# Two-layer graph neural network with edge attention, messages and row normalisation

A Trainium2 kernel in raw Bass, and a series of changes to it. Each change is traced through the code, then its result is given.

The kernel works through the edges as K = 453 items of up to 512 edges each, taken by destination block of 128 nodes for the first layer and the records, and by source block for the sums. Each stage opens its tensors and semaphores in an `ExitStack` and gives each engine that it uses its own stream in a `Block`. `setup_stage` builds the node table, counts the edges per block and derives where each item starts; the following stages weight and accumulate messages with mask matmuls, normalise and project, scatter edge records, sum them per node, and normalise and store. The loads, gathers and scatters of items run through `ahead` over six buffer slots, while their compute runs through `skewed`, whose steps overlap neighbouring items. Semaphores order the reuse of each slot, mostly with thresholds computed from the item number, and each DMA of a load adds 16 to its slot's semaphore.

## The kernel

This version passes the check below. Parts that the changes do not touch are left out, as marked.

~~~python
import concourse.bass as bass
from concourse import mybir
from contextlib import ExitStack
N = 6250
D = 128
E = 206250
FE = 64
P = 128
NB = (N + P - 1) // P
NBP = NB + 1
NP = NBP * P
PAD_NODE = NB * P
CH = 4
IT = CH * P
IT_BITS = IT.bit_length() - 1
EC = -(-(E + IT) // (P * 16)) * 16
EP = EC * P
SLOTS = 6
DEPTH = 3
K = -(-(E // IT + NB - DEPTH) // SLOTS) * SLOTS + DEPTH
KC = K + 2 * SLOTS
TW = D + 3
SW = D + 2
RW = D + 1
PARTS = 3
LAST = N - (NB - 1) * P
EARLY = 2
NG = 7
HG = 3
SKIP = float(1 << 22)
SLOPE = 0.2
EPS = 1e-5
LEAST = -1e30
MOST = 1e38
DST, SRC = 0, 1
assert K >= E // IT + NB and EP - IT >= E and K % SLOTS == DEPTH and KC <= 512 and IT == 1 << IT_BITS
f32, bf16, i32 = mybir.dt.float32, mybir.dt.bfloat16, mybir.dt.int32
ALU, ACT, AX = mybir.AluOpType, mybir.ActivationFunctionType, mybir.AxisListType
class Shared:
    pass
def at_least(eng, s, n):
    if not isinstance(n, int) or n > 0:
        eng.wait_ge(s, n)
def after(i, c, each):
    return i * each + each * (c // SLOTS + 1)
LOOPS = (K - DEPTH) // SLOTS
def skewed(eng, step):
    for c in range(DEPTH):
        step(0, c)
    with eng.Fori(0, LOOPS) as i:
        for c in range(DEPTH, DEPTH + SLOTS):
            step(i, c)
    for c in range(DEPTH, 2 * DEPTH):
        step(LOOPS, c)
def ahead(eng, work):
    for c in range(SLOTS):
        work(0, c)
    with eng.Fori(0, LOOPS - 1) as i:
        for c in range(SLOTS, 2 * SLOTS):
            work(i, c)
    for c in range(SLOTS, SLOTS + DEPTH):
        work(LOOPS - 1, c)
def item(i, c):
    return not isinstance(i, int) or 0 <= i * SLOTS + c < K
def setup_stage(nc, g, xn, xt, w, wt, a2, wm, wr, bm, br, src_h, dst_h):
    with ExitStack() as ctx:
        def sb(name, shape, dt=f32):
            return ctx.enter_context(nc.sbuf_tensor(name, shape, dt))
        def sem(name):
            return ctx.enter_context(nc.semaphore(name))
        HW = D + 2
        xts = sb("xt_sb", [P, NBP, P])
        w_sb = sb("w0_sb", [P, D])
        a_sb = sb("a_sb", [P, 2])
        wx = sb("wx", [P, HW])
        ids = sb("ids", [P, 2, EC], i32)
        hii = sb("hii", [P, 2, EC], i32)
        his = sb("his", [P, 2, EC], bf16)
        here = sb("here", [P, 2, EC], bf16)
        er_rest = sb("er_rest", [P, 2, NBP])
        elp = sb("elp", [P, NBP, 2])
        c128 = sb("c128", [P, P])
        cnt = sb("cnt", [P, 2, NBP])
        tot = sb("tot", [P, 2, NBP])
        run = sb("run", [P, 2, NBP])
        toti = sb("toti", [P, 2, NBP], i32)
        nit = sb("nit", [P, 2, NBP])
        itend = sb("itend", [P, 2, NBP])
        dlt = sb("dlt", [P, 2, NBP])
        junk = sb("junk", [P, NBP])
        col = sb("col", [P, 4])
        past = sb("past", [P, 2, KC])
        e0f = sb("e0f", [1, 2, KC])
        has = sb("has", [1, KC])
        low = sb("low", [P, 4])
        padrec = sb("padrec", [P, CH, RW])
        ps = [ctx.enter_context(nc.psum_tensor(f"ps_s{i}", [P, 512], f32)) for i in range(8)]
        s_ld, s_edge, s_tab, s_pad = (sem(f"su_{n}") for n in ("load", "edges", "table_stored", "pad_stored"))
        s_const, s_id, s_wx, s_wxc, s_h, s_hc, s_one, s_fix = (
            sem(f"su_{n}") for n in ("const", "ident", "wx", "wx_copied", "h", "h_copied", "one", "table_made"))
        s_low, s_lowt, s_lowm, s_lowb = (sem(f"su_{n}") for n in ("low", "low_turned", "low_least", "low_spread"))
        s_cnt, s_tot, s_col, s_it, s_itc, s_chain, s_padv = (
            sem(f"su_{n}") for n in ("counted", "totals", "columns", "items", "items_copied", "chain", "pad_made"))
        block = ctx.enter_context(nc.Block())
        groups = -(-NBP // HG)
        @block.sync
        def _(sp):
            sp.dma_start(ids[:, 0, :], dst_h.rearrange("(p c) -> p c", p=P)).then_inc(s_edge, 16)
            for to, of in ((w_sb[:, :], w), (wx[:, 0:D], wt), (a_sb[:, :], a2),
                           (xts[:, :, :], xt.rearrange("p (b n) -> p b n", n=P)),
                           (g.x[:, :, :], xn.rearrange("(b p) d -> p b d", p=P)),
                           (g.wmr[:, 0:D], wm[0:D, :]), (g.wm2[:, :], wm[D:D + FE, :]), (g.wmr[:, D:2 * D], wr),
                           (g.brow[:, 0, :], bm), (g.brow[:, 1, :], br)):
                sp.dma_start(to, of).then_inc(s_ld, 16)
            sp.dma_start(ids[:, 1, :], src_h.rearrange("(p c) -> p c", p=P)).then_inc(s_edge, 16)
            sp.wait_ge(s_fix, 1)
            sp.dma_start(g.table_d.rearrange("(b p) w -> p b w", p=P), g.table[:, :, :]).then_inc(s_tab, 16)
            sp.wait_ge(s_padv, 2)
            sp.dma_start(g.rec_d[E:E + IT, :].rearrange("(p j) w -> p j w", p=P), padrec[:, :, :]).then_inc(s_pad, 16)
            sp.wait_ge(s_tab, 16)
            sp.wait_ge(s_pad, 16)
            sp.wait_ge(s_ld, 160)
        @block.gpsimd
        def _(pool):
            pool.iota(g.iota[:, :], pattern=[[1, 512]], base=0, channel_multiplier=0, allow_small_or_imprecise_dtypes=True).then_inc(s_const, 1)
            pool.memset(g.ones[:, :], 1.0).then_inc(s_const, 1)
            pool.memset(g.onesb[:, :], 1.0).then_inc(s_const, 1)
            pool.iota(g.part[:, :], pattern=[[0, 1]], base=0, channel_multiplier=1, allow_small_or_imprecise_dtypes=True).then_inc(s_const, 1)
            pool.memset(c128[:, :], float(P)).then_inc(s_const, 1)
            pool.memset(cnt[:, :, NB:NBP], 0.0).then_inc(s_const, 1)
            pool.memset(g.ident[:, :], 0.0).then_inc(s_id, 1)
            pool.memset(g.tri[:, :], 0.0).then_inc(s_id, 1)
            pool.wait_ge(s_id, 2)
            pool.affine_select(out=g.ident[:, :], in_=g.ident[:, :], compare_op=ALU.not_equal, fill=1.0,
                               base=0, pattern=[[-1, P]], channel_multiplier=1).then_inc(s_id, 1)
            pool.affine_select(out=g.tri[:, :], in_=g.tri[:, :], compare_op=ALU.is_ge, fill=1.0,
                               base=0, pattern=[[-1, P]], channel_multiplier=1).then_inc(s_id, 1)
            pool.memset(padrec[:, :, 0:RW - 1], 0.0).then_inc(s_padv, 1)
            pool.memset(padrec[:, :, RW - 1:RW], float(PAD_NODE)).then_inc(s_padv, 1)
            pool.memset(g.acc[:, :, :], 0.0).then_inc(s_const, 1)
            pool.memset(g.erm[:, :, 1:2], LEAST).then_inc(s_const, 1)
            pool.memset(g.erm_parts[:, :, :, 1], 0.0).then_inc(s_const, 1)
            pool.wait_ge(s_id, 3)
            pool.tensor_copy(g.identb[:, :], g.ident[:, :]).then_inc(s_const, 1)
            pool.wait_ge(s_const, 1)
            pool.tensor_copy(g.iotab[:, :], g.iota[:, 0:P]).then_inc(s_const, 1)
        @block.scalar
        def _(act):
            act.wait_ge(s_wx, 1)
            nc.scalar.activation(wx[:, D:HW], ps[7][:, 0:2], ACT.Copy).then_inc(s_wxc, 1)
            for i in range(groups):
                nb = min(HG, NBP - HG * i)
                act.wait_ge(s_h, i + 1)
                nc.scalar.activation(g.table[:, HG * i:HG * i + nb, 0:HW],
                                     ps[i % 4][:, 0:nb * HW].rearrange("p (b w) -> p b w", w=HW), ACT.Copy).then_inc(s_hc, 1)
        @block.tensor
        def _(pe):
            pe.wait_ge(s_ld, 160)
            nc.tensor.matmul(ps[7][:, 0:2], w_sb[:, :], a_sb[:, :], start=True, stop=True).then_inc(s_wx, 1)
            pe.wait_ge(s_wxc, 1)
            for i in range(groups):
                at_least(pe, s_hc, i - 3)
                for n in range(min(HG, NBP - HG * i)):
                    h = nc.tensor.matmul(ps[i % 4][:, n * HW:(n + 1) * HW], xts[:, HG * i + n, :], wx[:, :], start=True, stop=True)
                h.then_inc(s_h, 1)
            pe.wait_ge(s_low, 1)
            pe.wait_ge(s_id, 4)
            pe.wait_ge(s_const, 3)
            nc.tensor.matmul(ps[6][0:1, 0:P], low[:, 0:1], g.ident[:, :], start=True, stop=True).then_inc(s_lowt, 1)
            pe.wait_ge(s_lowm, 1)
            nc.tensor.matmul(ps[6][:, P:P + 1], g.ones[0:1, :], low[0:1, 1:2], start=True, stop=True).then_inc(s_lowb, 1)
            pe.wait_ge(s_cnt, 1)
            nc.tensor.matmul(ps[4][:, 0:2 * NBP], g.ones[:, :], cnt[:, :, :].rearrange("p a b -> p (a b)"), start=True, stop=True).then_inc(s_tot, 1)
            for a in range(2):
                pe.wait_ge(s_col, 1)
                at_least(pe, s_itc, a)
                nc.tensor.matmul(ps[0][:, 0:KC], c128[0:NB, :], past[0:NB, a, :], start=True, stop=True)
                nc.tensor.matmul(ps[1][0:1, 0:KC], col[0:NB, 2 * a + 1:2 * a + 2], past[0:NB, a, :], start=True, stop=True).then_inc(s_it, 1)
        @block.vector
        def _(dve):
            chain = [0]
            def link(ins):
                chain[0] += 1
                ins.then_inc(s_chain, 1)
                dve.wait_ge(s_chain, chain[0])
            dve.wait_ge(s_hc, groups)
            nc.vector.tensor_reduce(low[:, 0:1], g.table[:, :, D], axis=AX.X, op=ALU.min).then_inc(s_low, 1)
# ... lines 188 to 193 left out
            link(nc.vector.tensor_copy(his[:, 0, :], hii[:, 0, :]))
            dve.wait_ge(s_lowb, 1)
            link(nc.vector.tensor_copy(g.elmin[:, :], ps[6][:, P:P + 1]))
            link(nc.vector.tensor_scalar(g.ermin[:, :, :], g.erm[:, :, 0:1], g.elmin[:, 0:1], None, ALU.add))
            for h in range(PARTS):
                link(nc.vector.tensor_copy(g.erm_parts[:, :, h, 0], (g.erm[:, :, 0], er_rest[:, 0, :], er_rest[:, 1, :])[h]))
                if h + 1 < PARTS:
                    link(nc.vector.tensor_tensor(er_rest[:, h, :], (g.erm[:, :, 0], er_rest[:, 0, :])[h], g.erm_parts[:, :, h, 0], ALU.subtract))
            link(nc.vector.tensor_scalar(elp[:, :, 0], g.table[:, :, D], g.elmin[:, 0:1], None, ALU.subtract))
            parts = g.table[:, :, SW:TW].bitcast(bf16)
            link(nc.vector.tensor_copy(parts[:, :, 0], elp[:, :, 0]))
            link(nc.vector.tensor_tensor(elp[:, :, 1], elp[:, :, 0], parts[:, :, 0], ALU.subtract))
            dve.wait_ge(s_one, 1)
            nc.vector.tensor_copy(parts[:, :, 1], elp[:, :, 1]).then_inc(s_fix, 1)
            dve.wait_ge(s_edge, 32)
            link(nc.vector.tensor_scalar(hii[:, 1, :], ids[:, 1, :], 7, None, ALU.arith_shift_right))
            link(nc.vector.tensor_copy(his[:, 1, :], hii[:, 1, :]))
            dve.wait_ge(s_const, 11)
            with dve.Fori(0, NB) as b:
                for a in range(2):
                    dve.wait_ge(s_chain, b * 2 + chain[0] + a - 1)
                    nc.vector.tensor_scalar(here[:, a, :], his[:, a, :], g.iota[:, bass.ds(b, 1)], 0.0, ALU.is_equal, ALU.add,
                                            accum_out=cnt[:, a, bass.ds(b, 1)]).then_inc(s_chain, 1)
            chain[0] += 2 * NB
            dve.wait_ge(s_chain, chain[0])
            nc.vector.tensor_copy(low[:, 2:3], cnt[:, 0, 0:1]).then_inc(s_cnt, 1)
            dve.wait_ge(s_tot, 1)
            link(nc.vector.tensor_copy(tot[:, :, :].rearrange("p a b -> p (a b)"), ps[4][:, 0:2 * NBP]))
            link(nc.vector.tensor_scalar(toti[:, :, :], tot[:, :, :], float(IT - 1), None, ALU.add))
            link(nc.vector.tensor_scalar(toti[:, :, :], toti[:, :, :], IT_BITS, None, ALU.arith_shift_right))
            link(nc.vector.tensor_copy(nit[:, :, :], toti[:, :, :]))
            for a in range(2):
                link(nc.vector.tensor_tensor_scan(itend[:, a, :], g.ones[:, 0:NBP], nit[:, a, :], 0.0, ALU.mult, ALU.add))
            link(nc.vector.tensor_tensor_scan(run[:, SRC, :], g.ones[:, 0:NBP], tot[:, SRC, :], 0.0, ALU.mult, ALU.add))
            link(nc.vector.tensor_tensor(g.base[:, :], run[:, SRC, :], tot[:, SRC, :], ALU.subtract))
            link(nc.vector.scalar_tensor_tensor(dlt[:, :, :], nit[:, :, :], -float(IT), tot[:, :, :], ALU.mult, ALU.add))
            for a in range(2):
                for i, t in enumerate((itend, dlt)):
                    link(nc.vector.scalar_tensor_tensor(junk[:, :], t[:, a, :], 1.0, g.ident[:, 0:NBP], ALU.mult, ALU.mult,
                                                        accum_out=col[:, 2 * a + i:2 * a + i + 1]))
                link(nc.vector.tensor_scalar(past[:, a, :], g.iota[:, 0:KC], col[:, 2 * a:2 * a + 1], None, ALU.is_ge))
            nc.vector.tensor_copy(low[:, 3:4], col[:, 0:1]).then_inc(s_col, 1)
            for a, cap in ((DST, EP - IT), (SRC, E)):
                dve.wait_ge(s_it, a + 1)
                link(nc.vector.tensor_copy(g.b128[:, a, :], ps[0][:, 0:KC]))
                if a == DST:
                    link(nc.vector.tensor_scalar(g.nid[:, :], g.b128[:, DST, :], g.part[:, 0:1], None, ALU.add))
                link(nc.vector.tensor_scalar(g.bt[:, a, :], g.b128[0:1, a, :], 1.0 / P, None, ALU.mult))
                link(nc.vector.scalar_tensor_tensor(e0f[:, a, :], g.iota[0:1, 0:KC], float(IT), ps[1][0:1, 0:KC], ALU.mult, ALU.add))
                nc.vector.tensor_scalar(g.e0t[:, a, :], e0f[:, a, :], float(cap), None, ALU.min).then_inc(s_itc, 1)
                if a == DST:
                    link(nc.vector.tensor_scalar(e0f[:, a, :], e0f[:, a, :], float(E), None, ALU.min))
# ... lines 246 to 255 left out
def first_layer_stage(nc, g, meta_h):
    with ExitStack() as ctx:
        def sb(name, shape, dt=f32):
            return ctx.enter_context(nc.sbuf_tensor(name, shape, dt))
        def sem(name):
            return ctx.enter_context(nc.semaphore(name))
        def bank(name, dt=f32):
            return ctx.enter_context(nc.psum_tensor(name, [P, CH * P], dt))
# ... lines 264 to 281 left out
         s_q, s_p, s_wgt, s_out, s_fade, s_acc, s_pass, s_apart, s_m1, s_m2, s_blank) = (
            sem(f"l1_{n}") for n in ("rel", "hot", "turned", "hot_t", "spread", "max", "sum", "leaky", "m",
                                     "grown", "kept", "picked", "z", "lz", "q", "p", "wgt", "out", "fade", "acc", "pass",
                                     "apart", "m1", "m2", "blank"))
        block = ctx.enter_context(nc.Block())
        @block.sync
        def _(sp):
            def load(i, c):
                s, k = c % SLOTS, i * SLOTS + c
                e0 = sp.value_load(g.e0t[0:1, DST, bass.ds(k, 1)], min_val=0, max_val=EP - IT)
                at_least(sp, s_rel, k - SLOTS + 1)
                at_least(sp, s_out, k - SLOTS + 1)
                sp.dma_start(meta[:, s, :, :], meta_h[bass.ds(e0, IT), :].rearrange("(j p) w -> p j w", p=P)).then_inc(meta_in[s], 16)
            ahead(sp, load)
            load(LOOPS - 1, SLOTS + DEPTH)
        @block.gpsimd
        def _(pool):
            def gather(i, c):
                s, k = c % SLOTS, i * SLOTS + c
                filled = pool.value_load(g.filled[0:1, bass.ds(k, 1)], min_val=0, max_val=CH)
                pool.wait_ge(meta_in[s], after(i, c, 16))
                at_least(pool, s_out, k - SLOTS + 1)
                pool.sem_inc(s_pass, 1)
                for j in range(CH):
                    with pool.If(filled > j):
                        pool.indirect_dma_start(out=rows[:, s, j, :], out_offset=None, in_=g.table_d,
                                                in_offset=bass.IndirectOffsetOnAxis(ap=meta[:, s, j, 0:1], axis=0)).then_inc(gathered[s], 16)
            nc.gpsimd.memset(rows[:, :, :, :], 0.0).then_inc(s_blank, 1)
            pool.wait_ge(s_blank, 1)
            ahead(pool, gather)
        @block.scalar
        def _(act):
            def mark(i, c):
                k = i * SLOTS + c
                act.wait_ge(s_rel, k + 1)
                at_least(act, s_hot, k)
                for j in range(CH):
                    apart_j = nc.scalar.activation(apart[:, j, :], g.iotab[:, :], ACT.Abs, bias=rel[:, c % 2, j:j + 1])
                apart_j.then_inc(s_apart, 1)
                act.wait_ge(s_apart, k + 1)
                at_least(act, s_wgt, k - 2)
                at_least(act, s_turned, k - 2)
                nc.scalar.activation(hot[:, c % DEPTH, :, :], apart[:, :, :], ACT.Relu, scale=-1.0, bias=1.0).then_inc(s_hot, 1)
            def step(i, c):
                k = i * SLOTS + c
                if isinstance(k, int) and k == 0:
                    mark(i, c)
                if item(i, c - 2):
                    act.wait_ge(s_q, k - 1)
                    at_least(act, s_wgt, k - 3)
                    nc.scalar.activation(sc[:, c % 2, 3, :], sc[:, c % 2, 2, :], ACT.Exp).then_inc(s_p, 1)
                if item(i, c):
                    act.wait_ge(s_turned, k + 1)
                    at_least(act, s_picked, k - 1)
                    at_least(act, s_max, k - 1)
                    nc.scalar.activation(hot_t[:, c % 2, :], ps_t[c % 2][:, :], ACT.Copy).then_inc(s_hot_t, 1)
                if item(i, c - 1):
                    act.wait_ge(s_grown, k)
                    at_least(act, s_acc, k - 3)
                    nc.scalar.activation(fade[:, (c - 1) % DEPTH, :], mx[:, (c - 1) % 2, 4:5], ACT.Exp, scale=-1.0).then_inc(s_fade, 1)
                if item(i, c + 1):
                    mark(i, c + 1)
            skewed(act, step)
        @block.tensor
        def _(pe):
            def step(i, c):
                k = i * SLOTS + c
                u, v = c % 2, (c - 1) % 2
# ... lines 350 to 356 left out
                if item(i, c):
                    pe.wait_ge(gathered[c % SLOTS], pe.value_load(g.moved[0:1, bass.ds(k, 1)], min_val=16, max_val=16 * CH * KC))
                    at_least(pe, s_max, k - 1)
                    for j in range(CH):
# ... lines 361 to 382 left out
        def _(dve):
            loaded = {}
            def block_of(i, c):
                if not item(i, c):
                    return None
                if (id(i), c) not in loaded:
                    loaded[id(i), c] = load_block(i, c)
                return loaded[id(i), c]
            def load_block(i, c):
                return bass.ds(dve.value_load(g.bt[0:1, DST, bass.ds(i * SLOTS + c, 1)], min_val=0, max_val=NB), 1)
            def within(i, c):
                k = i * SLOTS + c
                dve.wait_ge(meta_in[c % SLOTS], after(i, c, 16))
                nc.vector.tensor_scalar(rel[:, c % 2, :], meta[:, c % SLOTS, :, 1], -1.0, g.b128[:, DST, bass.ds(k, 1)], ALU.mult, ALU.add).then_inc(s_rel, 1)
            def step(i, c):
                k = i * SLOTS + c
                u, v = c % 2, (c - 1) % 2
# ... lines 400 to 415 left out
                if one:
                    dve.wait_ge(s_max, k)
                    nc.vector.tensor_tensor(mx[:, v, 1:2], mx[:, v, 0:1], g.ermin[:, b1, 0], ALU.add).then_inc(s_sum, 1)
                if two:
                    dve.wait_ge(s_z, k - 1)
                    nc.vector.scalar_tensor_tensor(sc[:, u, 1, :], sc[:, u, 0, :], SLOPE, sc[:, u, 0, :], ALU.mult, ALU.max).then_inc(s_lz, 1)
                if one:
                    dve.wait_ge(s_sum, k)
                    nc.vector.scalar_tensor_tensor(mx[:, v, 2:3], mx[:, v, 1:2], SLOPE, mx[:, v, 1:2], ALU.mult, ALU.max).then_inc(s_leaky, 1)
                if two:
                    dve.wait_ge(s_lz, k - 1)
                    nc.vector.tensor_tensor(sc[:, u, 2, :], sc[:, u, 1, :], er_m[:, :, 1], ALU.subtract).then_inc(s_q, 1)
                if one:
                    dve.wait_ge(s_leaky, k)
# ... lines 430 to 437 left out
                if one:
                    dve.wait_ge(s_m1, k)
                    nc.vector.tensor_tensor(m_parts[:, :, 1], mx[:, v, 3:4], m_parts[:, :, 0], ALU.subtract).then_inc(s_m2, 1)
                if b3 is not None:
                    dve.wait_ge(s_out, k - 2)
# ... lines 443 to 457 left out
def norm_project_stage(nc, g):
    with ExitStack() as ctx:
        def sb(name, shape, dt=f32):
            return ctx.enter_context(nc.sbuf_tensor(name, shape, dt))
        def sem(name):
            return ctx.enter_context(nc.semaphore(name))
# ... lines 464 to 469 left out
        ps_t = ctx.enter_context(nc.psum_tensor("ps_f", [P, 1024], f32))
        ps_y = [ctx.enter_context(nc.psum_tensor(f"ps_y{i}", [P, 1024], f32)) for i in range(2)]
        ps_r = ctx.enter_context(nc.psum_tensor("ps_r", [P, 1024], f32))
# ... lines 473 to 479 left out
        def group(q):
            return groups[q] if 0 <= q < len(groups) else None
        def of(tensor, bs):
            return tensor[:, bs[0]:bs[-1] + 1, :]
        def bank(ps, bs):
            return ps[:, 0:len(bs) * P].rearrange("p (b n) -> p b n", n=P)
        @block.gpsimd
        def _(pool):
            pool.wait_ge(s_bias, 1)
            for q, bs in enumerate(groups):
                pool.wait_ge(s_norm, q + 1)
                nc.gpsimd.tensor_tensor(of(g.sums, bs), of(g.x, bs), bias[:, :].unsqueeze(1).to_broadcast([P, len(bs), D]), ALU.add).then_inc(s_base, 1)
# ... lines 492 to 519 left out
        def _(pe):
            pe.wait_ge(s_row, 1)
            nc.tensor.matmul(ps_r[:, 0:D], g.ones[0:1, :], g.brow[:, 2, :], start=True, stop=True).then_inc(s_wide, 1)
            pe.wait_ge(s_half, 2)
            pe.wait_ge(s_bias, 1)
            for q, bs in enumerate(groups):
                pe.wait_ge(s_norm, q + 1)
                at_least(pe, s_cp, q)
                for n, b in enumerate(bs):
                    mm = nc.tensor.transpose(ps_t[:, n * P:(n + 1) * P], g.x[:, b, :], g.ident[:, :])
                mm.then_inc(s_turned, 1)
                pe.wait_ge(s_cp, q + 1)
                at_least(pe, s_r, q - 1)
                for n in range(len(bs)):
                    nc.tensor.matmul(ps_y[q % 2][:, n * D:(n + 1) * D], turned[:, q % 2, n, :], g.wmr[:, 0:D], start=True, stop=True)
                at_least(pe, s_sum, q)
                for n in range(len(bs)):
                    mm = nc.tensor.matmul(ps_r[:, n * D:(n + 1) * D], turned[:, q % 2, n, :], g.wmr[:, D:2 * D], start=True, stop=True)
                mm.then_inc(s_y, 1)
# ... lines 539 to 575 left out
def record_stage(nc, g, meta_h, dst_h, feat_h):
    with ExitStack() as ctx:
        def sb(name, shape, dt=f32):
            return ctx.enter_context(nc.sbuf_tensor(name, shape, dt))
        def sem(name):
            return ctx.enter_context(nc.semaphore(name))
# ... lines 582 to 596 left out
        ps_p = [ctx.enter_context(nc.psum_tensor(f"ps_p{i}", [P, 512], f32)) for i in range(2)]
        ps_g = [ctx.enter_context(nc.psum_tensor(f"ps_g{i}", [P, 512], f32)) for i in range(2)]
# ... lines 599 to 606 left out
        def _(sp):
            def load(i, c):
                s, k = c % SLOTS, i * SLOTS + c
                again = not isinstance(i, int) or c >= SLOTS
                moved = sp.value_load(g.moved[0:1, bass.ds(k - SLOTS, 1)], min_val=16, max_val=16 * CH * KC) if again else None
                e0 = sp.value_load(g.e0t[0:1, DST, bass.ds(k, 1)], min_val=0, max_val=EP - IT)
                if again:
                    sp.wait_ge(scattered[s], moved)
                sp.dma_start(meta[:, s, :, :], meta_h[bass.ds(e0, IT), :].rearrange("(j p) w -> p j w", p=P)).then_inc(edge_in[s], 16)
                sp.dma_start(dsts[:, s, :], dst_h[bass.ds(e0, IT)].unsqueeze(0).to_broadcast([P, IT])).then_inc(edge_in[s], 16)
                sp.dma_start(feat[:, s, :], feat_h[:, bass.ds(e0, IT)]).then_inc(edge_in[s], 16)
            ahead(sp, load)
            last = [(k % SLOTS, sp.value_load(g.moved[0:1, k:k + 1], min_val=16, max_val=16 * CH * KC)) for k in range(K - SLOTS, K)]
            for s, moved in last:
                sp.wait_ge(scattered[s], moved)
                sp.sem_inc(s_pass, 1)
        @block.gpsimd
        def _(pool):
            def scatter(i, c):
                s, k = c % SLOTS, i * SLOTS + c
                filled = pool.value_load(g.filled[0:1, bass.ds(k, 1)], min_val=0, max_val=CH)
                pool.wait_ge(s_to, k + 1)
                pool.wait_ge(s_src, k + 1)
                pool.wait_ge(s_rec, k + 1)
                pool.sem_inc(s_pass, 1)
                for j in range(CH):
                    with pool.If(filled > j):
                        pool.indirect_dma_start(out=g.rec_d, out_offset=bass.IndirectOffsetOnAxis(ap=to[:, s, j:j + 1], axis=0),
                                                in_=rec[:, s, j, :], in_offset=None,
                                                bounds_check=E - 1, oob_is_err=False).then_inc(scattered[s], 16)
            ahead(pool, scatter)
        @block.scalar
        def _(act):
            def step(i, c):
                k = i * SLOTS + c
                if item(i, c):
                    act.wait_ge(edge_in[c % SLOTS], after(i, c, 48))
                    at_least(act, s_hot_t, k)
                    act.sem_inc(s_pass, 1)
                    nc.scalar.activation(apart[:, :], dsts[:, c % SLOTS, :], ACT.Abs, bias=g.nid[:, bass.ds(k, 1)], scale=-1.0).then_inc(s_apart, 1)
                    act.wait_ge(s_apart, k + 1)
                    at_least(act, s_got, k - 1)
                    nc.scalar.activation(hot_t[:, c % 2, :], apart[:, :], ACT.Relu, scale=-1.0, bias=1.0).then_inc(s_hot_t, 1)
                if item(i, c - 1):
                    act.wait_ge(s_got, k)
                    act.wait_ge(edge_in[(c - 1) % SLOTS], after(i, c - 1, 48))
                    nc.scalar.activation(rec[:, (c - 1) % SLOTS, :, 0:D], ps_g[(c - 1) % 2][:, :].rearrange("p (j n) -> p j n", n=P),
                                         ACT.Copy).then_inc(s_rec, 1)
            skewed(act, step)
        @block.tensor
        def _(pe):
            def step(i, c):
                k = i * SLOTS + c
                if not item(i, c):
                    return
                u, s = c % 2, c % SLOTS
                b = pe.value_load(g.bt[0:1, DST, bass.ds(k, 1)], min_val=0, max_val=NB)
                pe.wait_ge(s_of, k + 1)
                at_least(pe, s_place, k - 1)
                at_least(pe, s_base, k - 1)
                nc.tensor.matmul(ps_p[u][:, 0:CH * NBP], g.tri[:, :], of[:, u, :, :].rearrange("p j b -> p (j b)"), start=True, stop=False)
                for j in range(CH - 1):
                    nc.tensor.matmul(ps_p[u][:, (j + 1) * NBP:CH * NBP].rearrange("p (j b) -> p j b", b=NBP), g.onesb[:, :],
                                     of[:, u, j, :].unsqueeze(1).to_broadcast([P, CH - 1 - j, NBP]), start=False, stop=j == CH - 2)
                for j in range(CH):
                    mm = nc.tensor.matmul(ps_p[u][:, CH * NBP:(CH + 1) * NBP], g.onesb[:, :], of[:, u, j, :], start=j == 0, stop=j == CH - 1)
                mm.then_inc(s_ranked, 1)
                pe.wait_ge(s_hot_t, k + 1)
                at_least(pe, s_rec, k - 1)
                for j in range(CH):
                    to_j = ps_g[u][:, j * P:(j + 1) * P]
                    for h in range(PARTS):
                        nc.tensor.matmul(to_j, hot_t[:, u, j * P:(j + 1) * P], g.parts[:, bass.ds(b, 1), h, :], start=h == 0, stop=False)
                    mm = nc.tensor.matmul(to_j, feat[:, s, j * P:(j + 1) * P], g.wm2[:, :], start=False, stop=True)
                mm.then_inc(s_got, 1)
            skewed(pe, step)
        @block.vector
        def _(dve):
            def step(i, c):
                k = i * SLOTS + c
                u, v, s = c % 2, (c - 1) % 2, c % SLOTS
                new, old = item(i, c), item(i, c - 1)
                if new:
                    dve.wait_ge(edge_in[s], after(i, c, 48))
                    at_least(dve, s_far, k - 1)
                    nc.vector.tensor_scalar(rel[:, u, :], meta[:, s, :, 1], g.b128[:, DST, bass.ds(k, 1)], None, ALU.subtract).then_inc(s_rel, 1)
                    at_least(dve, s_blk, k - 1)
                    nc.vector.tensor_scalar(shifted[:, u, :], meta[:, s, :, 0], 7, None, ALU.arith_shift_right).then_inc(s_shift, 1)
                if old:
                    dve.wait_ge(s_ranked, k)
# ... lines 697 to 700 left out
                if new:
                    dve.wait_ge(s_rel, k + 1)
                    at_least(dve, s_out_of, k - 1)
                    nc.vector.scalar_tensor_tensor(far[:, u, 0, :], rel[:, u, :], -(P - 1.0), rel[:, u, :], ALU.add, ALU.mult).then_inc(s_far, 1)
                if old:
                    dve.wait_ge(s_place, k)
                    nc.vector.tensor_tensor(g.base[:, :], g.base[:, :], ps_p[v][:, CH * NBP:(CH + 1) * NBP], ALU.add).then_inc(s_base, 1)
                if new:
                    dve.wait_ge(s_far, k + 1)
                    at_least(dve, s_to, k - 1)
                    nc.vector.tensor_scalar(far[:, u, 1, :], far[:, u, 0, :], 0.0, SKIP, ALU.is_gt, ALU.mult).then_inc(s_out_of, 1)
                if old:
                    at_least(dve, s_pos, k - 2)
                    nc.vector.tensor_tensor(mine[:, v, :, :], place[:, v, :, :], of[:, v, :, :], ALU.mult).then_inc(s_mine, 1)
                if new:
                    dve.wait_ge(s_out_of, k + 1)
# ... lines 717 to 723 left out
                if new:
# ... lines 725 to 727 left out
                    nc.vector.tensor_tensor(of[:, u, :, :], g.iota[:, 0:NBP].unsqueeze(1).to_broadcast([P, CH, NBP]),
                                            blk[:, u, :].unsqueeze(2).to_broadcast([P, CH, NBP]), ALU.is_equal).then_inc(s_of, 1)
                if old:
                    dve.wait_ge(s_pos, k)
                    nc.vector.tensor_tensor(to[:, (c - 1) % SLOTS, :], pos[:, v, :], far[:, v, 1, :], ALU.add).then_inc(s_to, 1)
                if new:
                    nc.vector.tensor_copy(rec[:, s, :, RW - 1], meta[:, s, :, 0]).then_inc(s_src, 1)
            skewed(dve, step)
def sum_stage(nc, g):
    with ExitStack() as ctx:
        def sb(name, shape, dt=f32):
            return ctx.enter_context(nc.sbuf_tensor(name, shape, dt))
        def sem(name):
            return ctx.enter_context(nc.semaphore(name))
        def upper(words):
            return words.bitcast(bf16)[:, :, 1::2]
# ... lines 744 to 748 left out
        ps_a = [ctx.enter_context(nc.psum_tensor(f"ps_a{i}", [P, 512], f32)) for i in range(DEPTH)]
# ... lines 750 to 754 left out
        def _(sp):
            def load(i, c):
                s, k = c % SLOTS, i * SLOTS + c
                e0 = sp.value_load(g.e0t[0:1, SRC, bass.ds(k, 1)], min_val=0, max_val=E)
                at_least(sp, s_sum, k - SLOTS + 1)
                sp.dma_start(rec[:, s, :, :], g.rec_d[bass.ds(e0, IT), :].rearrange("(p j) w -> p j w", p=P)).then_inc(rec_in[s], 16)
            ahead(sp, load)
        @block.gpsimd
        def _(pool):
            def step(i, c):
                k = i * SLOTS + c
                if not item(i, c):
                    return
                u = c % DEPTH
                pool.wait_ge(s_left, k + 1)
                at_least(pool, s_sum, k - DEPTH + 1)
                nc.gpsimd.tensor_tensor(left[:, u, 1, :, :], left[:, u, 0, :, :], upper(left[:, u, 0, :, :]), ALU.subtract).then_inc(s_rest, 1)
            skewed(pool, step)
        @block.scalar
        def _(act):
            def step(i, c):
                k = i * SLOTS + c
                if not item(i, c):
                    return
                u = c % DEPTH
                act.wait_ge(s_rel, k + 1)
                at_least(act, s_hot_a, k)
                for j in range(EARLY):
                    apart_j = nc.scalar.activation(apart[:, j, :], g.iotab[:, :], ACT.Abs, scale=-1.0, bias=rel[:, u, j:j + 1])
                apart_j.then_inc(s_apart, 1)
                act.wait_ge(s_apart, k + 1)
                at_least(act, s_sum, k - DEPTH + 1)
                nc.scalar.activation(hot[:, u, 0:EARLY, :], apart[:, :, :], ACT.Relu, scale=-1.0, bias=1.0).then_inc(s_hot_a, 1)
            skewed(act, step)
        @block.tensor
        def _(pe):
            def step(i, c):
                k = i * SLOTS + c
                if not item(i, c):
                    return
                u, s = c % DEPTH, c % SLOTS
                parts = (rec[:, s, :, 0:D], left[:, u, 0, :, :], left[:, u, 1, :, :])
                pe.wait_ge(s_hot_a, k + 1)
                pe.wait_ge(s_hot_b, k + 1)
                at_least(pe, s_acc, k - DEPTH + 1)
                for h in range(PARTS):
                    if h > 0:
                        pe.wait_ge((s_left, s_rest)[h - 1], k + 1)
                    for j in range(CH):
                        mm = nc.tensor.matmul(ps_a[u][:, 0:D], hot[:, u, j, :], upper(parts[h])[:, j, :],
                                              start=h == j == 0, stop=h == PARTS - 1 and j == CH - 1)
                mm.then_inc(s_sum, 1)
            skewed(pe, step)
        @block.vector
        def _(dve):
            def step(i, c):
                k = i * SLOTS + c
                u, v, s = c % DEPTH, (c - 2) % DEPTH, c % SLOTS
                if item(i, c):
                    dve.wait_ge(rec_in[s], after(i, c, 16))
                    at_least(dve, s_sum, k - DEPTH + 1)
                    nc.vector.tensor_scalar(rel[:, u, :], rec[:, s, :, RW - 1], g.b128[:, SRC, bass.ds(k, 1)], None, ALU.subtract).then_inc(s_rel, 1)
                    nc.vector.tensor_tensor(left[:, u, 0, :, :], rec[:, s, :, 0:D], upper(rec[:, s, :, 0:D]), ALU.subtract).then_inc(s_left, 1)
                b = bass.ds(dve.value_load(g.bt[0:1, SRC, bass.ds(k - 2, 1)], min_val=0, max_val=NB), 1) if item(i, c - 2) else None
                if item(i, c):
                    dve.wait_ge(s_rel, k + 1)
                    for j in range(EARLY, CH):
                        hot_j = nc.vector.tensor_scalar(hot[:, u, j, :], g.iotab[:, :], rel[:, u, j:j + 1], None, ALU.is_equal)
                    hot_j.then_inc(s_hot_b, 1)
                if b is not None:
                    dve.wait_ge(s_sum, k - 1)
                    at_least(dve, s_acc, k - 2)
                    nc.vector.tensor_tensor(g.sums[:, b, :], g.sums[:, b, :], ps_a[v][:, 0:D].unsqueeze(1), ALU.add).then_inc(s_acc, 1)
            skewed(dve, step)
def norm_store_stage(nc, g, out):
    with ExitStack() as ctx:
        def sb(name, shape, dt=f32):
            return ctx.enter_context(nc.sbuf_tensor(name, shape, dt))
        def sem(name):
            return ctx.enter_context(nc.semaphore(name))
# ... lines 835 to 840 left out
        def stat(i, bs):
            return st[:, i, bs[0]:bs[-1] + 1]
        @block.sync
        def _(sp):
            for q, bs in enumerate(groups):
                sp.wait_ge(s_norm, q + 1)
                full = [b for b in bs if (b + 1) * P <= N]
                if full:
                    sp.dma_start(out[full[0] * P:(full[-1] + 1) * P, :].rearrange("(b p) d -> p b d", p=P),
                                 g.sums[:, full[0]:full[-1] + 1, :]).then_inc(s_out, 16)
            if LAST < P:
                sp.dma_start(out[(NB - 1) * P:N, :], g.sums[0:LAST, NB - 1, :]).then_inc(s_out, 16)
            stores = sum(1 for bs in groups if (bs[0] + 1) * P <= N) + (LAST < P)
            sp.wait_ge(s_out, 16 * stores)
        @block.scalar
        def _(act):
            for q in range(len(groups) + 1):
                if q > 0:
                    act.wait_ge(s_var, q)
                    nc.scalar.activation(stat(4, groups[q - 1]), stat(3, groups[q - 1]), ACT.Sqrt).then_inc(s_root, 1)
                if q < len(groups):
                    act.wait_ge(s_mean, q + 1)
                    at_least(act, s_sq, q)
                    for n, b in enumerate(groups[q]):
                        sq = nc.scalar.activation(square[:, n, :], g.sums[:, b, :], ACT.Square, bias=st[:, 1, b:b + 1], accum_out=st[:, 2, b:b + 1])
                    sq.then_inc(s_sq, 1)
        @block.vector
        def _(dve):
            for q in range(len(groups) + 1):
                if q < len(groups):
                    new = groups[q]
                    nc.vector.tensor_reduce(stat(0, new), g.sums[:, new[0]:new[-1] + 1, :], axis=AX.X, op=ALU.add).then_inc(s_new, 1)
                    dve.wait_ge(s_new, q + 1)
                    nc.vector.tensor_scalar(stat(1, new), stat(0, new), -1.0 / D, None, ALU.mult).then_inc(s_mean, 1)
                if q > 0:
                    old = groups[q - 1]
                    dve.wait_ge(s_sq, q)
                    nc.vector.tensor_scalar(stat(3, old), stat(2, old), 1.0 / D, EPS, ALU.mult, ALU.add).then_inc(s_var, 1)
                    dve.wait_ge(s_root, q)
                    nc.vector.reciprocal(stat(5, old), stat(4, old)).then_inc(s_rstd, 1)
                    dve.wait_ge(s_rstd, q)
                    dve.wait_ge(s_mean, q)
                    for b in old:
                        row = nc.vector.tensor_scalar(g.sums[:, b, :], g.sums[:, b, :], st[:, 1, b:b + 1], st[:, 5, b:b + 1], ALU.add, ALU.mult)
                    row.then_inc(s_norm, 1)
def gnn_two_layers(nc, xn, xt, w, wt, a2, wm, wr, bm, br, src_h, dst_h, meta_h, feat_h, out):
    with ExitStack() as ctx:
        def sb(name, shape, dt=f32):
            return ctx.enter_context(nc.sbuf_tensor(name, shape, dt))
        g = Shared()
        g.table_d = nc.dram_tensor("node_table", (NP, TW), f32).ap()
        g.rec_d = nc.dram_tensor("records", (E + IT, RW), f32).ap()
# ... lines 893 to 927 left out
def kernel(x, src, dst, edge_attr_32, edge_attr_32_n2, L0_gnn_W, L0_gnn_a_left, L0_gnn_a_right,
# ... lines 929 to 932 left out
    def rows(a, n, fill):
        a = np.asarray(a)
        return np.concatenate([a, np.full((n - len(a),) + a.shape[1:], fill, a.dtype)])
# ... lines 936 to 947 left out
    args = [nc.dram_tensor(n, a.shape, mybir.dt.from_np(a.dtype), kind="ExternalInput").ap() for n, a in ins.items()]
    args.append(nc.dram_tensor("out", (N, D), f32, kind="ExternalOutput").ap())
# ... lines 950 to 953 left out
~~~

## The check

Each version is built for the chip and then run in the instruction-level simulator with its race detector on. The run must end, and the outputs must be finite and agree with the reference within bounds. A version can fail by a data race (a PSUM bank conflict among them), a semaphore race, a deadlock, NaN or inf, wrong values, a read of memory that it has not written, or a refusal by the build. The simulator fills memory that was never written with NaN and refuses most reads of bytes that still belong to an earlier tile.

## Change 1, to the kernel above

This one passes the check and is taken as given; a later change starts from it.

~~~diff
--- before.py
+++ after.py
@@ -99,8 +99,8 @@
         s_const, s_id, s_wx, s_wxc, s_h, s_hc, s_one, s_fix = (
             sem(f"su_{n}") for n in ("const", "ident", "wx", "wx_copied", "h", "h_copied", "one", "table_made"))
         s_low, s_lowt, s_lowm, s_lowb = (sem(f"su_{n}") for n in ("low", "low_turned", "low_least", "low_spread"))
-        s_cnt, s_tot, s_col, s_it, s_itc, s_chain, s_padv = (
-            sem(f"su_{n}") for n in ("counted", "totals", "columns", "items", "items_copied", "chain", "pad_made"))
+        s_src, s_sign, s_pass, s_cnt, s_tot, s_col, s_it, s_itc, s_chain, s_padv = (
+            sem(f"su_{n}") for n in ("src", "sign", "pass", "counted", "totals", "columns", "items", "items_copied", "chain", "pad_made"))
         block = ctx.enter_context(nc.Block())
         groups = -(-NBP // HG)
         @block.sync
~~~

## Change 2, on top of change 1

~~~diff
--- before.py
+++ after.py
@@ -26,6 +26,7 @@
 LAST = N - (NB - 1) * P
 EARLY = 2
 NG = 7
+NS = NB * 2 // 3 | 1
 HG = 3
 SKIP = float(1 << 22)
 SLOPE = 0.2
@@ -44,12 +45,18 @@
 def after(i, c, each):
     return i * each + each * (c // SLOTS + 1)
 LOOPS = (K - DEPTH) // SLOTS
+def rounds(eng, n, first, work):
+    with eng.Fori(0, n // 2) as pair:
+        i = pair * 2
+        for c in range(first, first + 2 * SLOTS):
+            work(i, c)
+    if n % 2:
+        for c in range(first, first + SLOTS):
+            work(n - 1, c)
 def skewed(eng, step):
     for c in range(DEPTH):
         step(0, c)
-    with eng.Fori(0, LOOPS) as i:
-        for c in range(DEPTH, DEPTH + SLOTS):
-            step(i, c)
+    rounds(eng, LOOPS, DEPTH, step)
     for c in range(DEPTH, 2 * DEPTH):
         step(LOOPS, c)
 def ahead(eng, work):
@@ -81,6 +88,9 @@
         elp = sb("elp", [P, NBP, 2])
         c128 = sb("c128", [P, P])
         cnt = sb("cnt", [P, 2, NBP])
+        half = sb("half", [P, NS + 1])
+        sign = sb("sign", [P, 2, EC], bf16)
+        above = sb("above", [P, NS + 1])
         tot = sb("tot", [P, 2, NBP])
         run = sb("run", [P, 2, NBP])
         toti = sb("toti", [P, 2, NBP], i32)
@@ -153,6 +163,17 @@
                 act.wait_ge(s_h, i + 1)
                 nc.scalar.activation(g.table[:, HG * i:HG * i + nb, 0:HW],
                                      ps[i % 4][:, 0:nb * HW].rearrange("p (b w) -> p b w", w=HW), ACT.Copy).then_inc(s_hc, 1)
+            def count(n, a):
+                nc.scalar.activation(sign[:, a, :], his[:, 1, :], ACT.Sign, bias=half[:, bass.ds(n, 1)],
+                                     accum_out=above[:, bass.ds(n, 1)]).then_inc(s_sign, 1)
+            act.wait_ge(s_src, 3)
+            for a in range(2):
+                count(a, a)
+            with act.Fori(1, (NS + 1) // 2) as pair:
+                for a in range(2):
+                    act.wait_ge(s_sign, pair * 2 + a - 1)
+                    act.sem_inc(s_pass, 1)
+                    count(pair * 2 + a, a)
         @block.tensor
         def _(pe):
             pe.wait_ge(s_ld, 160)
@@ -206,16 +227,31 @@
             dve.wait_ge(s_one, 1)
             nc.vector.tensor_copy(parts[:, :, 1], elp[:, :, 1]).then_inc(s_fix, 1)
             dve.wait_ge(s_edge, 32)
-            link(nc.vector.tensor_scalar(hii[:, 1, :], ids[:, 1, :], 7, None, ALU.arith_shift_right))
-            link(nc.vector.tensor_copy(his[:, 1, :], hii[:, 1, :]))
+            nc.vector.tensor_scalar(hii[:, 1, :], ids[:, 1, :], 7, None, ALU.arith_shift_right).then_inc(s_src, 1)
+            dve.wait_ge(s_src, 1)
+            nc.vector.tensor_copy(his[:, 1, :], hii[:, 1, :]).then_inc(s_src, 1)
             dve.wait_ge(s_const, 11)
-            with dve.Fori(0, NB) as b:
+            nc.vector.tensor_scalar(half[:, :], g.iota[:, 0:NS + 1], -1.0, 0.5, ALU.mult, ALU.add).then_inc(s_src, 1)
+            dve.wait_ge(s_src, 3)
+            def count(slot, a, b):
+                nc.vector.tensor_scalar(here[:, slot, :], his[:, a, :], g.iota[:, bass.ds(b, 1)], 0.0, ALU.is_equal, ALU.add,
+                                        accum_out=cnt[:, a, bass.ds(b, 1)]).then_inc(s_chain, 1)
+            with dve.Fori(0, NB - NS) as b:
                 for a in range(2):
                     dve.wait_ge(s_chain, b * 2 + chain[0] + a - 1)
-                    nc.vector.tensor_scalar(here[:, a, :], his[:, a, :], g.iota[:, bass.ds(b, 1)], 0.0, ALU.is_equal, ALU.add,
-                                            accum_out=cnt[:, a, bass.ds(b, 1)]).then_inc(s_chain, 1)
-            chain[0] += 2 * NB
+                    count(a, a, b + a * NS)
+            chain[0] += 2 * (NB - NS)
+            dve.wait_ge(s_chain, chain[0] - 1)
+            count(0, DST, NB - NS)
+            with dve.Fori(0, NS // 2) as pair:
+                for slot in (1, 0):
+                    dve.wait_ge(s_chain, pair * 2 + chain[0] + 1 - slot)
+                    count(slot, DST, pair * 2 + NB - NS + 2 - slot)
+            chain[0] += NS
             dve.wait_ge(s_chain, chain[0])
+            dve.wait_ge(s_sign, NS + 1)
+            link(nc.vector.tensor_tensor(cnt[:, SRC, 0:NS], above[:, 0:NS], above[:, 1:NS + 1], ALU.subtract))
+            link(nc.vector.tensor_scalar(cnt[:, SRC, 0:NS], cnt[:, SRC, 0:NS], 0.5, None, ALU.mult))
             nc.vector.tensor_copy(low[:, 2:3], cnt[:, 0, 0:1]).then_inc(s_cnt, 1)
             dve.wait_ge(s_tot, 1)
             link(nc.vector.tensor_copy(tot[:, :, :].rearrange("p a b -> p (a b)"), ps[4][:, 0:2 * NBP]))
@@ -294,6 +330,7 @@
                 sp.dma_start(meta[:, s, :, :], meta_h[bass.ds(e0, IT), :].rearrange("(j p) w -> p j w", p=P)).then_inc(meta_in[s], 16)
             ahead(sp, load)
             load(LOOPS - 1, SLOTS + DEPTH)
+            sp.wait_ge(meta_in[K % SLOTS], after(LOOPS - 1, SLOTS + DEPTH, 16))
         @block.gpsimd
         def _(pool):
             def gather(i, c):
~~~

The change unrolls `skewed` by two rounds, moves the first `NS` source-block counts to the scalar engine as differences of `Sign` sums, and adds a final `meta_in` wait. Two things are to be checked: whether the `s_src`, `s_sign` and `s_chain` waits order every reuse of `sign` and `here` and every read of `above`, and whether steps traced by `rounds` keep the original items, slots and thresholds.

`NS` is 33. `act.wait_ge(s_src, 3)` stands behind the vector writes of `hii`, `his[:, 1, :]` and `half`. The scalar engine makes 34 counts; before count n >= 2 it waits for `s_sign` at n - 1, so count n - 2, the previous writer of that `sign` slot, is done. On the vector engine 16 trips make 32 counts, each waiting for all but the latest; count 32 then takes `here` slot 0 after 31 counts, and the pair loop keeps that distance. `above` is read behind `dve.wait_ge(s_sign, NS + 1)`, all 34. Reuse and reads are ordered.

`LOOPS` is 75: 37 pairs take steps 3 to 446 and the integer round 74 takes 447 to 452. i + c // 6 + 1 is the slot's load count for any c, and 6i leaves the residues by 6, 3 and 2 alone, so items, slots and thresholds hold.

`item(74, 9)` is false, so item 453 is loaded but not marked. The sync engine's wait on `meta_in[3]` asks for 1216; items 3, 9 to 453 make 76 loads of 16, exactly that.

Verdict: it passes the check.

Result: the version passed the check.

## Change 3, to the kernel above

~~~diff
--- before.py
+++ after.py
@@ -44,20 +44,24 @@
 def after(i, c, each):
     return i * each + each * (c // SLOTS + 1)
 LOOPS = (K - DEPTH) // SLOTS
+def rounds(eng, n, first, work):
+    with eng.Fori(0, n // 2) as pair:
+        i = pair * 2
+        for c in range(first, first + 2 * SLOTS):
+            work(i, c)
+    if n % 2:
+        for c in range(first, first + SLOTS):
+            work(n - 1, c)
 def skewed(eng, step):
     for c in range(DEPTH):
         step(0, c)
-    with eng.Fori(0, LOOPS) as i:
-        for c in range(DEPTH, DEPTH + SLOTS):
-            step(i, c)
+    rounds(eng, LOOPS, DEPTH, step)
     for c in range(DEPTH, 2 * DEPTH):
         step(LOOPS, c)
 def ahead(eng, work):
     for c in range(SLOTS):
         work(0, c)
-    with eng.Fori(0, LOOPS - 1) as i:
-        for c in range(SLOTS, 2 * SLOTS):
-            work(i, c)
+    rounds(eng, LOOPS - 1, SLOTS, work)
     for c in range(SLOTS, SLOTS + DEPTH):
         work(LOOPS - 1, c)
 def item(i, c):
~~~

The change adds `rounds`, which puts two rounds in each loop iteration and traces an odd last round with an integer `i`, and uses it in `skewed` and `ahead`. Two things are to be checked: whether `after` and the slot indices stay right for `c` across two rounds, and whether some engine waits for the first layer's extra load of item `K` before `meta` is given up.

`after(i, c, 16)` is 16 times i + c // 6 + 1. With `i = pair * 2` and c up to 17 this still counts the loads of the slot up to item 6i + c. As 6i is a multiple of 6, 3 and 2, `c % SLOTS`, `c % DEPTH` and `c % 2` name the right slots. The first place holds.

`load(LOOPS - 1, SLOTS + DEPTH)` fetches item 74 * 6 + 9 = 453 into `meta` slot 3, its 76th load, taking `meta_in[3]` to 1216. `gather` ends at item 452. `within` also waits on `meta_in`; it raises the `s_rel` that `mark` needs one item ahead, under `if item(i, c + 1):`. With a register i that test is always true, and the last trip took item 453. 75 is odd, so round 74 now has an integer i, and 453 < 453 is false. The slot's last awaited load is item 447, at 1200.

By the Trainium skill's DMA page only the full completion count shows that data has landed. The stage gives up `meta` while that load may still write, which is a race with the bytes' next user.

Verdict: it fails with a data race.

Result: the version failed with a data race.

~~~text
RaceCondition: Single-core race (core 0)
WRITE(den) without proper synchronization with prior op WRITE(meta1) that updates meta_in3 to 1216, but this WRITE only waited on meta_in3 >= 1200. The prior op is SDMA packets on HWDGE queue of SP (qSPDynamicHW) engines 0,1,2,3,4,5,6,7,8,9,10,11,12,13,14,15 (#467 on engine 0).
Prior Instruction I-821 :  SP DMACopy out=[dt.int32@meta1_set+24:[[48, 128], [2, 4], [1, 2]], R64[SP_bcreg0_lo:SP_bcreg0_hi]] in=[dt.int32@meta_h_set:R[SP_tmp_819][[2, 128], [256, 4], [1, 2]], R64[SP_bcreg0_lo:SP_bcreg0_hi]] queue=qSPDynamicHW mode=Copy oob_is_err=True cce_op=AluOpType.bypass single_packet=False ant_dge_precooked=True  update:S[meta_in3]+=16
[cut]
~~~

## Change 4, on top of change 2

~~~diff
--- before.py
+++ after.py
@@ -62,9 +62,7 @@
 def ahead(eng, work):
     for c in range(SLOTS):
         work(0, c)
-    with eng.Fori(0, LOOPS - 1) as i:
-        for c in range(SLOTS, 2 * SLOTS):
-            work(i, c)
+    rounds(eng, LOOPS - 1, SLOTS, work)
     for c in range(SLOTS, SLOTS + DEPTH):
         work(LOOPS - 1, c)
 def item(i, c):
@@ -233,20 +231,17 @@
             dve.wait_ge(s_const, 11)
             nc.vector.tensor_scalar(half[:, :], g.iota[:, 0:NS + 1], -1.0, 0.5, ALU.mult, ALU.add).then_inc(s_src, 1)
             dve.wait_ge(s_src, 3)
-            def count(slot, a, b):
-                nc.vector.tensor_scalar(here[:, slot, :], his[:, a, :], g.iota[:, bass.ds(b, 1)], 0.0, ALU.is_equal, ALU.add,
+            def count(a, b):
+                nc.vector.tensor_scalar(here[:, a, :], his[:, a, :], g.iota[:, bass.ds(b, 1)], 0.0, ALU.is_equal, ALU.add,
                                         accum_out=cnt[:, a, bass.ds(b, 1)]).then_inc(s_chain, 1)
             with dve.Fori(0, NB - NS) as b:
                 for a in range(2):
                     dve.wait_ge(s_chain, b * 2 + chain[0] + a - 1)
-                    count(a, a, b + a * NS)
+                    count(a, b + a * NS)
             chain[0] += 2 * (NB - NS)
-            dve.wait_ge(s_chain, chain[0] - 1)
-            count(0, DST, NB - NS)
-            with dve.Fori(0, NS // 2) as pair:
-                for slot in (1, 0):
-                    dve.wait_ge(s_chain, pair * 2 + chain[0] + 1 - slot)
-                    count(slot, DST, pair * 2 + NB - NS + 2 - slot)
+            with dve.Fori(NB - NS, NB) as b:
+                dve.wait_ge(s_chain, b + (chain[0] - (NB - NS)))
+                count(0, b)
             chain[0] += NS
             dve.wait_ge(s_chain, chain[0])
             dve.wait_ge(s_sign, NS + 1)
~~~

The change makes `ahead` use `rounds` too, and counts the remaining destination blocks in one loop that always writes `here[:, 0, :]`. Two things are to be checked: whether the `s_chain` threshold in the loop from `NB - NS` to `NB` orders each write of `here[:, 0, :]` after the previous one, and whether `ahead` still issues every item once with the right slot and wait values.

Let C be `chain[0]` after the first loop, whose 16 trips made 32 counts. In the new loop b runs from 16 to 48 and the wait asks for `s_chain` at C + b - 16. At b = 16 that is every earlier count, and at each later b also every count this loop has made. Only then does `count(0, b)` write `here[:, 0, :]`, so each write follows the completion of the one before. The 33 trips add 33 increments, which `chain[0] += NS` records.

`ahead` issues items 0 to 5, then calls `rounds` with n = 74. That is even: 37 pairs with c from 6 to 17 cover items 6 to 449, and no integer round follows. The closing calls are items 450 to 452, so each of the 453 items is issued once. i * 6 is a multiple of six, so `c % SLOTS` is the item's slot, and `after` counts one load more for c = 12 to 17 than for c = 6 to 11, as the second round needs.

The extra item 453 stays awaited: `meta_in[3]` at 1216 equals 76 loads of 16.

Verdict: it passes the check.

Result: the version passed the check.

## Change 5, to the kernel above

~~~diff
--- before.py
+++ after.py
@@ -44,20 +44,24 @@
 def after(i, c, each):
     return i * each + each * (c // SLOTS + 1)
 LOOPS = (K - DEPTH) // SLOTS
+def rounds(eng, n, first, work):
+    with eng.Fori(0, n // 2) as pair:
+        i = pair * 2
+        for c in range(first, first + 2 * SLOTS):
+            work(i, c)
+    if n % 2:
+        for c in range(first, first + SLOTS):
+            work(n - 1, c)
 def skewed(eng, step):
     for c in range(DEPTH):
         step(0, c)
-    with eng.Fori(0, LOOPS) as i:
-        for c in range(DEPTH, DEPTH + SLOTS):
-            step(i, c)
+    rounds(eng, LOOPS, DEPTH, step)
     for c in range(DEPTH, 2 * DEPTH):
         step(LOOPS, c)
 def ahead(eng, work):
     for c in range(SLOTS):
         work(0, c)
-    with eng.Fori(0, LOOPS - 1) as i:
-        for c in range(SLOTS, 2 * SLOTS):
-            work(i, c)
+    rounds(eng, LOOPS - 1, SLOTS, work)
     for c in range(SLOTS, SLOTS + DEPTH):
         work(LOOPS - 1, c)
 def item(i, c):
@@ -294,6 +298,7 @@
                 sp.dma_start(meta[:, s, :, :], meta_h[bass.ds(e0, IT), :].rearrange("(j p) w -> p j w", p=P)).then_inc(meta_in[s], 16)
             ahead(sp, load)
             load(LOOPS - 1, SLOTS + DEPTH)
+            sp.wait_ge(meta_in[K % SLOTS], after(LOOPS - 1, SLOTS + DEPTH, 16))
         @block.gpsimd
         def _(pool):
             def gather(i, c):
~~~

The change makes `skewed` and `ahead` run two rounds per loop iteration through `rounds`, and has the sync engine of `first_layer_stage` wait on `meta_in[K % SLOTS]` after its last load. Two things are to be checked: whether that wait's threshold equals the total of all loads into that slot, and whether `item`, `after` and the slot indices agree between looped and integer rounds.

`load(LOOPS - 1, SLOTS + DEPTH)` is `load(74, 9)`: item 453, slot 3. Slot 3 receives items 3, 9, 15 and so on to 453, which is 76 loads of 16, or 1216. `K % SLOTS` is 3, and `after(74, 9, 16)` is 74 * 16 + 32 = 1216. The threshold is the full total, so the sync engine leaves its stream only when that last copy into `meta` has landed.

`skewed` takes steps 0 to 2, then 37 pairs with c from 3 to 14 for steps 3 to 446, then integer round 74 for 447 to 452, then 453 to 455 to drain. `ahead` has 74 rounds, 37 pairs, and no integer round. For any split of an item k into 6i + c, `after` gives 16 * (k // 6 + 1), and the residues by 6, 3 and 2 are those of k.

`item` differs only for `item(74, 9)`, now false, so the scalar engine marks items 0 to 452. The load of item 453 asks for `s_rel` and `s_out` at 448, counts that the items up to 447 give, so it cannot stall.

Verdict: it passes the check.

Result: the version passed the check.

## Change 6, on top of change 5

~~~diff
--- before.py
+++ after.py
@@ -61,7 +61,9 @@
 def ahead(eng, work):
     for c in range(SLOTS):
         work(0, c)
-    rounds(eng, LOOPS - 1, SLOTS, work)
+    with eng.Fori(0, LOOPS - 1) as i:
+        for c in range(SLOTS, 2 * SLOTS):
+            work(i, c)
     for c in range(SLOTS, SLOTS + DEPTH):
         work(LOOPS - 1, c)
 def item(i, c):
@@ -298,7 +300,6 @@
                 sp.dma_start(meta[:, s, :, :], meta_h[bass.ds(e0, IT), :].rearrange("(j p) w -> p j w", p=P)).then_inc(meta_in[s], 16)
             ahead(sp, load)
             load(LOOPS - 1, SLOTS + DEPTH)
-            sp.wait_ge(meta_in[K % SLOTS], after(LOOPS - 1, SLOTS + DEPTH, 16))
         @block.gpsimd
         def _(pool):
             def gather(i, c):
~~~

The change returns `ahead` to a single-round loop and removes the sync engine's closing wait on `meta_in[K % SLOTS]`, while `skewed` keeps using `rounds`. Two things are to be checked: whether the load of item `K` into `meta` is still waited for by some engine before the stage ends, and whether the items and thresholds of `ahead` still match those of the `skewed` consumers.

`load(LOOPS - 1, SLOTS + DEPTH)` still fetches item 74 * 6 + 9 = 453 into `meta` slot 3. It is the slot's 76th load and takes `meta_in[3]` to 1216, the value the deleted line asked for. `gather` runs items 0 to 452. `within` waits on `meta_in` and raises the `s_rel` that `mark` needs one item ahead, under `if item(i, c + 1):`. `skewed` still uses `rounds`; 75 is odd, so round 74 has an integer i, and `item(74, 9)` tests 453 < 453. Item 453 is not taken up, and the slot's last awaited load is item 447, at 1200.

The second place holds. `ahead` issues 6, then 74 trips of six, then three: items 0 to 452. Item 447 is (73, 9) there and (74, 3) in `skewed`, and `after` gives 1200 for both.

The sync engine has only issued the last copy. The Trainium skill's DMA page lets nothing short of the full completion count stand for landed data. `meta` is given up with that write unawaited, so the next tensor on slot 3's bytes races with it.

Verdict: it fails with a data race.

Result: the version failed with a data race.

~~~text
RaceCondition: Single-core race (core 0)
WRITE(den) without proper synchronization with prior op WRITE(meta1) that updates meta_in3 to 1216, but this WRITE only waited on meta_in3 >= 1200. The prior op is SDMA packets on HWDGE queue of SP (qSPDynamicHW) engines 0,1,2,3,4,5,6,7,8,9,10,11,12,13,14,15 (#467 on engine 0).
Prior Instruction I-687 :  SP DMACopy out=[dt.int32@meta1_set+24:[[48, 128], [2, 4], [1, 2]], R64[SP_bcreg0_lo:SP_bcreg0_hi]] in=[dt.int32@meta_h_set:R[SP_tmp_685][[2, 128], [256, 4], [1, 2]], R64[SP_bcreg0_lo:SP_bcreg0_hi]] queue=qSPDynamicHW mode=Copy oob_is_err=True cce_op=AluOpType.bypass single_packet=False ant_dge_precooked=True  update:S[meta_in3]+=16
[cut]
~~~

## Change 7, to the kernel above

~~~diff
--- before.py
+++ after.py
@@ -776,14 +776,14 @@
                 k = i * SLOTS + c
                 if not item(i, c):
                     return
-                u = c % DEPTH
+                u = c % 2
                 act.wait_ge(s_rel, k + 1)
                 at_least(act, s_hot_a, k)
                 for j in range(EARLY):
                     apart_j = nc.scalar.activation(apart[:, j, :], g.iotab[:, :], ACT.Abs, scale=-1.0, bias=rel[:, u, j:j + 1])
                 apart_j.then_inc(s_apart, 1)
                 act.wait_ge(s_apart, k + 1)
-                at_least(act, s_sum, k - DEPTH + 1)
+                at_least(act, s_sum, k - 1)
                 nc.scalar.activation(hot[:, u, 0:EARLY, :], apart[:, :, :], ACT.Relu, scale=-1.0, bias=1.0).then_inc(s_hot_a, 1)
             skewed(act, step)
         @block.tensor
~~~

The change makes the scalar engine in `sum_stage` index `rel` and `hot` by `c % 2` instead of `c % DEPTH`, and wait for `s_sum` at `k - 1`. Two things are to be checked: whether the `s_sum` wait covers the last reader of the `hot` slot being overwritten, and whether the `rel` and `hot` slots used are those that the vector and tensor engines use for the same item.

At item k the scalar engine writes `hot[:, u, 0:EARLY, :]` with u = k % 2 after `s_sum` reaches k - 1. At item 2 it needs 1, so item 0's matmuls have left slot 0; at item 3 it needs 2, which clears item 1 from slot 1. At item 4 it needs 3, while the tensor engine reads slot 0 for item 3, which only 4 would cover. This wait falls short, but first at item 4.

The vector engine writes `rel[:, u, :]` and the masks j = 2 and 3 of `hot` with u = c % 3, and the tensor engine reads `hot[:, u, j, :]` with c % 3. For item 2 these use slot 2, and the scalar engine slot 0. It takes `rel` from slot 0; that slot is at least written, but nothing orders the read with item 3's write there, a second fault. The tensor engine's waits `s_hot_a` and `s_hot_b` at 3 both pass, and its matmul with j = 0 reads `hot[:, 2, 0, :]`, where the scalar engine never writes.

Item 4's overwrite needs `s_sum` at 3, which follows these matmuls, so the read of unwritten `hot` bytes, perhaps still an earlier tensor's, comes before it.

Verdict: it reads memory that it has not written, or goes out of bounds.

Result: the version read memory that it had not written, or went out of bounds.

~~~text
RuntimeError: Attempt to read data for sbuf tensor hot3 (id: 92) accessed memory that's potentially conflicting with
  - rec2 (line 579, 
~~~

## Change 8, to the kernel above

~~~diff
--- before.py
+++ after.py
@@ -792,11 +792,11 @@
                 k = i * SLOTS + c
                 if not item(i, c):
                     return
-                u, s = c % DEPTH, c % SLOTS
+                u, s = c % 2, c % SLOTS
                 parts = (rec[:, s, :, 0:D], left[:, u, 0, :, :], left[:, u, 1, :, :])
                 pe.wait_ge(s_hot_a, k + 1)
                 pe.wait_ge(s_hot_b, k + 1)
-                at_least(pe, s_acc, k - DEPTH + 1)
+                at_least(pe, s_acc, k - 1)
                 for h in range(PARTS):
                     if h > 0:
                         pe.wait_ge((s_left, s_rest)[h - 1], k + 1)
~~~

The change makes the tensor engine in `sum_stage` pick its `hot`, `left` and `ps_a` slots by `c % 2` instead of `c % DEPTH`, and wait for `s_acc` at `k - 1`. Two things are to be checked: whether these slots are those that the other engines write and read for the same item, and whether the `s_acc` wait covers the last read of the `ps_a` bank being overwritten.

The vector engine writes `left[:, u, 0, :, :]` and two masks of `hot` with u = c % 3; the scalar engine and Pool use c % 3 for the rest. The tensor engine now reads by c % 2. Items 0 and 1 agree, but for item 2 it reads slot 0 of `left` and `hot`, while the others filled slot 2.

For those matmuls it waits for `s_left` at 3, the vector engine's writes for items 0 to 2. The next write of `left` slot 0 is item 3's. It waits for `at_least(dve, s_sum, k - DEPTH + 1)`, here 1, which item 0's last matmul gives. Nothing places it before or after item 2's read of the same slot: a race on `left`. The vector engine issues that write ahead of item 3's `hot_j`, whose slot 0 has the same fault.

The `s_acc` place fails too. Item 2 fills `ps_a[0]`, yet the vector engine takes item 2 from `ps_a[2]`; item 4 overwrites `ps_a[0]` after 3, though item 3's read of it needs 4. Both need `s_sum` or `s_acc` counts that come only after item 2's matmuls.

Verdict: it fails with a data race.

Result: the version failed with a data race.

~~~text
RaceCondition: Single-core race (core 0)
READ(left) without proper synchronization with prior op WRITE(left) which is DVE instruction #12549, but this READ is only synchronized with DVE instructions through #12547.
Prior Instruction I-6501 : DVE TensorTensor out=[dt.float32@left_set:[[3072, 128], [1, 512]]] in=[dt.float32@rec3_set+1548:[[3096, 128], [129, 4], [1, 128]], dt.bfloat16@rec3_set+3097:[[6192, 128], [258, 4], [2, 128]]] op=AluOpType.subtract  update:S[sm_left]++1
Current Instruction I-6306 :  PE Matmult wait:S[sm_left]>=3 out=[dt.float32@ps_a0_set:[[512, 128], [1, 128]]] in=[dt.bfloat16@left_set+1:[[6144, 128], [2, 128]], dt.bfloat16@hot3_set:[[1536, 128], [1, 128]]] start_tensor_calc=False stop_tensor_calc=False tile_size=(128, 128) tile_position=(0, 0) 
~~~

## Change 9, on top of change 2

~~~diff
--- before.py
+++ after.py
@@ -62,9 +62,7 @@
 def ahead(eng, work):
     for c in range(SLOTS):
         work(0, c)
-    with eng.Fori(0, LOOPS - 1) as i:
-        for c in range(SLOTS, 2 * SLOTS):
-            work(i, c)
+    rounds(eng, LOOPS - 1, SLOTS, work)
     for c in range(SLOTS, SLOTS + DEPTH):
         work(LOOPS - 1, c)
 def item(i, c):
@@ -233,20 +231,17 @@
             dve.wait_ge(s_const, 11)
             nc.vector.tensor_scalar(half[:, :], g.iota[:, 0:NS + 1], -1.0, 0.5, ALU.mult, ALU.add).then_inc(s_src, 1)
             dve.wait_ge(s_src, 3)
-            def count(slot, a, b):
-                nc.vector.tensor_scalar(here[:, slot, :], his[:, a, :], g.iota[:, bass.ds(b, 1)], 0.0, ALU.is_equal, ALU.add,
+            def count(a, b):
+                nc.vector.tensor_scalar(here[:, a, :], his[:, a, :], g.iota[:, bass.ds(b, 1)], 0.0, ALU.is_equal, ALU.add,
                                         accum_out=cnt[:, a, bass.ds(b, 1)]).then_inc(s_chain, 1)
             with dve.Fori(0, NB - NS) as b:
                 for a in range(2):
                     dve.wait_ge(s_chain, b * 2 + chain[0] + a - 1)
-                    count(a, a, b + a * NS)
+                    count(a, b + a * NS)
             chain[0] += 2 * (NB - NS)
-            dve.wait_ge(s_chain, chain[0] - 1)
-            count(0, DST, NB - NS)
-            with dve.Fori(0, NS // 2) as pair:
-                for slot in (1, 0):
-                    dve.wait_ge(s_chain, pair * 2 + chain[0] + 1 - slot)
-                    count(slot, DST, pair * 2 + NB - NS + 2 - slot)
+            with dve.Fori(NB - NS, NB) as b:
+                dve.wait_ge(s_chain, b + (chain[0] - (NB - NS)))
+                count(0, b)
             chain[0] += NS
             dve.wait_ge(s_chain, chain[0])
             dve.wait_ge(s_sign, NS + 1)
@@ -330,7 +325,6 @@
                 sp.dma_start(meta[:, s, :, :], meta_h[bass.ds(e0, IT), :].rearrange("(j p) w -> p j w", p=P)).then_inc(meta_in[s], 16)
             ahead(sp, load)
             load(LOOPS - 1, SLOTS + DEPTH)
-            sp.wait_ge(meta_in[K % SLOTS], after(LOOPS - 1, SLOTS + DEPTH, 16))
         @block.gpsimd
         def _(pool):
             def gather(i, c):
~~~

The change moves `ahead` to `rounds`, counts the remaining destination blocks in one loop on `here[:, 0, :]`, and removes the sync engine's closing `meta_in` wait. Two things are to be checked: whether the `s_chain` threshold in that loop orders successive writes of `here[:, 0, :]`, and whether some engine still waits for the load of item `K` before `meta` and its semaphore are given up.

Let C be `chain[0]` after the first loop's 32 counts. The new loop runs b from 16 to 48 and waits for `s_chain` at C + b - 16, which is every count before this one. Each write of `here[:, 0, :]` therefore follows the previous one's completion, and 33 increments match `chain[0] += NS`. The first place holds.

`load(LOOPS - 1, SLOTS + DEPTH)` puts item 453 into `meta` slot 3. Loads 3, 9 and so on to 453 are 76, so `meta_in[3]` ends at 1216. The deleted line was the sync engine's wait for it. `ahead` with 37 pairs covers items 0 to 452, so `gather` asks for no more. `within` serves `mark` through `s_rel`, one item ahead, under `if item(i, c + 1):`. In `skewed` the odd 75th round has i = 74 as an integer, and 453 < 453 is false. The slot's last awaited load is item 447, `after` = 1200.

Issuing the copy on the sync queue does not complete it; the Trainium skill's DMA page makes the completion semaphore the only proof. `meta` passes on with that write unordered, a race for the tensor that follows there.

Verdict: it fails with a data race.

Result: the version failed with a data race.

~~~text
RaceCondition: Single-core race (core 0)
WRITE(den) without proper synchronization with prior op WRITE(meta1) that updates meta_in3 to 1216, but this WRITE only waited on meta_in3 >= 1200. The prior op is SDMA packets on HWDGE queue of SP (qSPDynamicHW) engines 0,1,2,3,4,5,6,7,8,9,10,11,12,13,14,15 (#467 on engine 0).
Prior Instruction I-884 :  SP DMACopy out=[dt.int32@meta1_set+24:[[48, 128], [2, 4], [1, 2]], R64[SP_bcreg0_lo:SP_bcreg0_hi]] in=[dt.int32@meta_h_set:R[SP_tmp_882][[2, 128], [256, 4], [1, 2]], R64[SP_bcreg0_lo:SP_bcreg0_hi]] queue=qSPDynamicHW mode=Copy oob_is_err=True cce_op=AluOpType.bypass single_packet=False ant_dge_precooked=True  update:S[meta_in3]+=16
[cut]
~~~
